# Neighbour gather moved from indirect DMA to an on-chip GpSimd gather, with the first layer's projection and quantile weights re-laid out to match

A Trainium2 kernel in Tile, reviewed for correctness before it was run.

## The reference

~~~python
import numpy as np
import jax
import jax.numpy as jnp
def _softmax(x, axis=-1):
    return jax.nn.softmax(x, axis=axis)
def _gelu(x):
    return jax.nn.gelu(x, approximate=True)
def _silu(x):
    return jax.nn.silu(x)
def _sigmoid(x):
    return jax.nn.sigmoid(x)
def _layernorm(x, axis=-1, eps=1e-5):
    m = jnp.mean(x, axis=axis, keepdims=True)
    v = jnp.var(x, axis=axis, keepdims=True)
    return (x - m) / jnp.sqrt(v + eps)
def _scatter_add(tgt, idx, src, axis=0):
    return tgt.at[idx].add(src)
def _segment_sum(src, seg, n):
    return jax.ops.segment_sum(src, seg, n)
kernel_name = 'mk_adj_resnorm_d2_adj_64_f97448'
def setup_inputs(seed: int = 0):
    np.random.seed(seed)
    _w = jnp.asarray
    def _rec_inputs():
        import jax
        import jax.numpy as jnp
        _gk = jax.random.key(seed)
        x = -0.003407 + 1.001 * jax.random.normal(jax.random.fold_in(_gk, 1), (16, 1024, 64), jnp.float32)
        _a = jax.random.bernoulli(jax.random.fold_in(_gk, 2), 0.0078125, (16, 1024, 1024))
        _a = jnp.logical_or(_a, jnp.swapaxes(_a, -1, -2))
        _a = jnp.logical_or(_a, jnp.eye(1024, dtype=bool))
        _af = _a.astype(jnp.float32)
        adj = _af
        _nm = jnp.ones((16, 1024), dtype=bool)
        nodemask = _nm
        return x, adj, nodemask
    x, adj, nodemask = _rec_inputs()
    def _L0_gnn_setup():
        import jax, jax.numpy as jnp
        import numpy as np
        TAUS = [0.25, 0.5, 0.75]
        QWEIGHTS = [0.25, 0.5, 0.25]
        T_THRESH = 10
        K_DIL = 2
        EPS_GIN = 0.0
        def _dilate_adj(adj, mask):
            B, N, _ = adj.shape
            eye = jnp.eye(N, dtype=bool)
            adj_ = jnp.where(eye[None], 1.0, adj)
            nb = (adj_ > 0) & (~eye)[None]
            m = nb.sum(-1)
            rank = jnp.cumsum(nb, axis=-1) - 1
            skip = jnp.where(m > T_THRESH, (m + K_DIL - 1) // K_DIL, 1)
            do_dil = (skip > 1) & mask
            removed = nb & do_dil[..., None] & ((rank + 1) % skip[..., None] == 0)
            rem = removed | jnp.swapaxes(removed, 1, 2)
            return jnp.where(rem, 0.0, adj_)
        def _weighted_nanquantile_agg(x, valid):
            B, N, C = x.shape
            big = jnp.finfo(x.dtype).max / 4
            vals = jnp.where(valid[..., None], x[:, None, :, :], big)
            sv = jnp.sort(vals, axis=2)
            m = valid.sum(-1)
            mf = m.astype(x.dtype)
            def gather(idx):
                idxb = jnp.broadcast_to(idx[:, :, None, None], (B, N, 1, C))
                return jnp.take_along_axis(sv, idxb, axis=2)[:, :, 0, :]
            agg = jnp.zeros_like(x)
            for tau, wt in zip(TAUS, QWEIGHTS):
                pos = jnp.clip(tau * (mf - 1.0), 0.0)
                lo = jnp.floor(pos).astype(jnp.int32)
                hi = jnp.ceil(pos).astype(jnp.int32)
                frac = (pos - lo.astype(x.dtype))[..., None]
                q = gather(lo) * (1.0 - frac) + gather(hi) * frac
                agg = agg + wt * q
            return jnp.where((m > 0)[..., None], agg, 0.0)
        key = jax.random.key(seed)
        k0, k1, k2, k3 = jax.random.split(key, 4)
        B, N, C, H, CO = (4, 512, 64, 128, 64)
        x = jax.random.normal(k0, (B, N, C), dtype=jnp.float32)
        u = jax.random.uniform(k1, (B, N, N))
        a = (u < 0.03).astype(jnp.float32)
        adj = jnp.maximum(a, jnp.swapaxes(a, 1, 2))
        mask = jnp.broadcast_to(jnp.arange(N) < N - 32, (B, N))
        W1 = jax.random.normal(k2, (C, H), dtype=jnp.float32) * (1.0 / np.sqrt(C))
        b1 = jnp.zeros((H,), dtype=jnp.float32)
        W2 = jax.random.normal(k3, (H, CO), dtype=jnp.float32) * (1.0 / np.sqrt(H))
        b2 = jnp.zeros((CO,), dtype=jnp.float32)
        return {'x': x, 'adj': adj, 'mask': mask, 'W1': W1, 'b1': b1, 'W2': W2, 'b2': b2}
    _L0_gnn_all = _L0_gnn_setup()
    _L0_gnn_in = {k: v for k, v in _L0_gnn_all.items() if k in ('W1', 'b1', 'W2', 'b2', )}
    del _L0_gnn_all
    def _L1_gnn_setup():
        import jax, jax.numpy as jnp
        import numpy as np
        B, N, H = (4, 512, 64)
        key = jax.random.key(seed)
        ks = jax.random.split(key, 11)
        s = 0.05
        return {'t': jnp.float32(0.5), 'h': jax.random.normal(ks[0], (B, N, H), dtype=jnp.float32), 'adjacency': jax.random.uniform(ks[1], (B, N, N), dtype=jnp.float32), 'W1': jax.random.normal(ks[2], (2 * H, H), dtype=jnp.float32) * s, 'b1': jax.random.normal(ks[3], (H,), dtype=jnp.float32) * s, 'W2': jax.random.normal(ks[4], (H, H), dtype=jnp.float32) * s, 'b2': jax.random.normal(ks[5], (H,), dtype=jnp.float32) * s, 'E1': jax.random.normal(ks[6], (2 * H, H), dtype=jnp.float32) * s, 'be1': jax.random.normal(ks[7], (H,), dtype=jnp.float32) * s, 'E2': jax.random.normal(ks[8], (H, 1), dtype=jnp.float32) * s, 'be2': jax.random.normal(ks[9], (1,), dtype=jnp.float32) * s}
    _L1_gnn_all = _L1_gnn_setup()
    _L1_gnn_in = {k: v for k, v in _L1_gnn_all.items() if k in ('t', 'W1', 'b1', 'W2', 'b2', 'E1', 'be1', 'E2', 'be2', )}
    del _L1_gnn_all
    return {
        "x": x,
        "adj": adj,
        "nodemask": nodemask,
        "L0_gnn_W1": _L0_gnn_in["W1"],
        "L0_gnn_b1": _L0_gnn_in["b1"],
        "L0_gnn_W2": _L0_gnn_in["W2"],
        "L0_gnn_b2": _L0_gnn_in["b2"],
        "L1_gnn_t": _L1_gnn_in["t"],
        "L1_gnn_W1": _L1_gnn_in["W1"],
        "L1_gnn_b1": _L1_gnn_in["b1"],
        "L1_gnn_W2": _L1_gnn_in["W2"],
        "L1_gnn_b2": _L1_gnn_in["b2"],
        "L1_gnn_E1": _L1_gnn_in["E1"],
        "L1_gnn_be1": _L1_gnn_in["be1"],
        "L1_gnn_E2": _L1_gnn_in["E2"],
        "L1_gnn_be2": _L1_gnn_in["be2"],
    }
def reference(x, adj, nodemask, L0_gnn_W1, L0_gnn_b1, L0_gnn_W2, L0_gnn_b2, L1_gnn_t, L1_gnn_W1, L1_gnn_b1, L1_gnn_W2, L1_gnn_b2, L1_gnn_E1, L1_gnn_be1, L1_gnn_E2, L1_gnn_be2):
    import jax
    import jax.numpy as jnp
    def _L0_gnn_ref(x, adj, mask, W1, b1, W2, b2):
        import jax, jax.numpy as jnp
        import numpy as np
        TAUS = [0.25, 0.5, 0.75]
        QWEIGHTS = [0.25, 0.5, 0.25]
        T_THRESH = 10
        K_DIL = 2
        EPS_GIN = 0.0
        def _dilate_adj(adj, mask):
            B, N, _ = adj.shape
            eye = jnp.eye(N, dtype=bool)
            adj_ = jnp.where(eye[None], 1.0, adj)
            nb = (adj_ > 0) & (~eye)[None]
            m = nb.sum(-1)
            rank = jnp.cumsum(nb, axis=-1) - 1
            skip = jnp.where(m > T_THRESH, (m + K_DIL - 1) // K_DIL, 1)
            do_dil = (skip > 1) & mask
            removed = nb & do_dil[..., None] & ((rank + 1) % skip[..., None] == 0)
            rem = removed | jnp.swapaxes(removed, 1, 2)
            return jnp.where(rem, 0.0, adj_)
        def _weighted_nanquantile_agg(x, valid):
            B, N, C = x.shape
            big = jnp.finfo(x.dtype).max / 4
            vals = jnp.where(valid[..., None], x[:, None, :, :], big)
            sv = jnp.sort(vals, axis=2)
            m = valid.sum(-1)
            mf = m.astype(x.dtype)
            def gather(idx):
                idxb = jnp.broadcast_to(idx[:, :, None, None], (B, N, 1, C))
                return jnp.take_along_axis(sv, idxb, axis=2)[:, :, 0, :]
            agg = jnp.zeros_like(x)
            for tau, wt in zip(TAUS, QWEIGHTS):
                pos = jnp.clip(tau * (mf - 1.0), 0.0)
                lo = jnp.floor(pos).astype(jnp.int32)
                hi = jnp.ceil(pos).astype(jnp.int32)
                frac = (pos - lo.astype(x.dtype))[..., None]
                q = gather(lo) * (1.0 - frac) + gather(hi) * frac
                agg = agg + wt * q
            return jnp.where((m > 0)[..., None], agg, 0.0)
        dtp = x.dtype
        adj_d = _dilate_adj(adj, mask)
        agg = _weighted_nanquantile_agg(x, adj_d > 0)
        out = (1.0 + EPS_GIN) * x + agg
        h = jax.nn.relu(jnp.einsum('bnc,ch->bnh', out, W1) + b1)
        y = jnp.einsum('bnh,ho->bno', h, W2) + b2
        return y * mask[..., None].astype(dtp)
    def _L1_gnn_ref(t, h, adjacency, W1, b1, W2, b2, E1, be1, E2, be2):
        import jax, jax.numpy as jnp
        import numpy as np
        B, N, H = (4, 512, 64)
        messages = jnp.einsum('bij,bjh->bih', adjacency, h)
        node_in = jnp.concatenate([h, messages], axis=-1)
        dh = jnp.tanh(node_in @ W1 + b1) @ W2 + b2
        hd = h.shape[-1]
        pi = h @ E1[:hd]
        pj = h @ E1[hd:]
        eh = jnp.tanh(pi[:, :, None, :] + pj[:, None, :, :] + be1)
        edge_updates = (eh @ E2)[..., 0] + be2[0]
        _ = adjacency + edge_updates
        return dh
    x = _layernorm(x + _L0_gnn_ref(x, adj, nodemask, L0_gnn_W1, L0_gnn_b1, L0_gnn_W2, L0_gnn_b2), axis=-1)
    x = _layernorm(x + _L1_gnn_ref(L1_gnn_t, x, adj, L1_gnn_W1, L1_gnn_b1, L1_gnn_W2, L1_gnn_b2, L1_gnn_E1, L1_gnn_be1, L1_gnn_E2, L1_gnn_be2), axis=-1)
    return x
~~~

## The kernel before

This version passed the check below.

~~~python
from contextlib import ExitStack
import concourse.bass as bass
import concourse.tile as tile
from concourse import mybir
from concourse.bass import ds
from concourse.masks import make_identity
from concourse._compat import with_exitstack
F32 = mybir.dt.float32
F16 = mybir.dt.float16
BF16 = mybir.dt.bfloat16
I32 = mybir.dt.int32
U8 = mybir.dt.uint8
AF = mybir.ActivationFunctionType
ALU = mybir.AluOpType
AX = mybir.AxisListType
PSUM = bass.MemoryType.PSUM
P = 128
K = 40
BIG = 8.0e37
OOB = 65536.0
ROUND = 8388608.0
T_THRESH = 10.0
TAUS = ((0.25, 0.25), (0.5, 0.5), (0.75, 0.25))
EPS = 1e-5
@with_exitstack
def kernel_body(
    ctx: ExitStack,
    tc: tile.TileContext,
    x: bass.AP,
    adj: bass.AP,
    nodemask: bass.AP,
    w1a: bass.AP,
    b1a: bass.AP,
    w2a: bass.AP,
    b2a: bass.AP,
    w1b: bass.AP,
    b1b: bass.AP,
    w2b: bass.AP,
    b2b: bass.AP,
    out: bass.AP,
):
    nc = tc.nc
    B, N, C = x.shape
    H = w1a.shape[1]
    NT = N // P
    HALF = N // 2
    HT = NT // 2
    x_rows = x.rearrange("b n c -> (b n) c")
    const = ctx.enter_context(tc.tile_pool(name="const", bufs=1))
    rows = ctx.enter_context(tc.tile_pool(name="rows", bufs=2))
    held = ctx.enter_context(tc.tile_pool(name="held", bufs=NT))
    work = ctx.enter_context(tc.tile_pool(name="work", bufs=2))
    ps_t = ctx.enter_context(tc.tile_pool(name="ps_t", bufs=2, space=PSUM))
    ps_m = ctx.enter_context(tc.tile_pool(name="ps_m", bufs=2, space=PSUM))
    ident = const.tile([P, P], F32, name="ident")
    make_identity(nc, ident)
    ident_h = const.tile([P, P], BF16, name="ident_h")
    nc.vector.tensor_copy(ident_h, ident)
    off_diag = const.tile([P, P], BF16, name="off_diag")
    nc.vector.tensor_scalar(off_diag, ident, -1.0, 1.0, op0=ALU.mult, op1=ALU.add)
    upper = const.tile([P, P], F32, name="upper")
    nc.gpsimd.memset(upper, 1.0)
    nc.gpsimd.affine_select(out=upper, in_=upper, compare_op=ALU.is_ge, fill=0.0, base=0,
                            pattern=[[1, P]], channel_multiplier=-1)
    ones_row = const.tile([P, N], BF16, name="ones_row")
    nc.vector.memset(ones_row, 1.0)
    down = const.tile([P, N], F32, name="down")
    nc.gpsimd.iota(down, pattern=[[-1, N]], base=N, channel_multiplier=0,
                   allow_small_or_imprecise_dtypes=True)
    slot = const.tile([P, K], F32, name="slot")
    nc.gpsimd.iota(slot, pattern=[[1, K]], base=0, channel_multiplier=0,
                   allow_small_or_imprecise_dtypes=True)
    big = const.tile([P, 1], F32, name="big")
    nc.vector.memset(big, BIG)
    eps = const.tile([P, 1], F32, name="eps")
    nc.vector.memset(eps, EPS)
    degree = const.tile([P, B * NT], F32, name="degree")
    def row_of(v, n, name):
        t = const.tile([P, n], F32, name=name)
        nc.sync.dma_start(t, bass.AP(tensor=v.tensor, offset=v.offset, ap=[[0, P], [1, n]]))
        return t
    def column_of(v, n, name):
        t = const.tile([n, 1], F32, name=name)
        nc.sync.dma_start(t, v.rearrange("(n o) -> n o", o=1))
        return t
    def matrix_of(v, name):
        t = const.tile(list(v.shape), F32, name=name)
        nc.sync.dma_start(t, v)
        return t
    w1a_s, w2a_s = matrix_of(w1a, "w1a_s"), matrix_of(w2a, "w2a_s")
    w1b_s, w2b_s = matrix_of(w1b, "w1b_s"), matrix_of(w2b, "w2b_s")
    b1a_c, b1b_c = column_of(b1a, H, "b1a_c"), column_of(b1b, C, "b1b_c")
    b2a_r, b2b_r = row_of(b2a, C, "b2a_r"), row_of(b2b, C, "b2b_r")
    mask = const.tile([P, B * NT], F32, name="mask")
    mask_u8 = const.tile([B * NT, P], U8, name="mask_u8")
    nc.sync.dma_start(mask_u8, nodemask.rearrange("b (t p) -> (b t) p", p=P))
    mask_f = const.tile([B * NT, P], F32, name="mask_f")
    nc.vector.tensor_scalar(mask_f, mask_u8, 0.0, None, op0=ALU.not_equal)
    mask_p = ps_m.tile([P, 512], F32, name="mask_p", tag="m")
    nc.tensor.transpose(mask_p[:, :B * NT], mask_f, ident[:B * NT, :B * NT])
    nc.scalar.copy(mask, mask_p[:, :B * NT])
    def bcast(v, n):
        return v[:, :, None].to_broadcast([v.shape[0], v.shape[1], n])
    def load_x(b):
        t = work.tile([P, NT, C], F32, name="x_s")
        nc.sync.dma_start(t, x[b].rearrange("(t p) c -> p t c", p=P))
        return t
    def dilate(adj_b, mask_b):
        adj_t = work.tile([P, NT, N], F32, name="adj_t", bufs=1)
        kept, removed = [], []
        for t in range(NT):
            blk = slice(t * P, (t + 1) * P)
            a = rows.tile([P, N], F32, name="a", bufs=3)
            nc.sync.dma_start(a, adj_b[blk, :])
            for h in range(2):
                p = ps_t.tile([P, HT, P], F32, name="p_adj", tag="ta")
                for j in range(HT):
                    col = (h * HT + j) * P
                    nc.tensor.transpose(p[:, j, :], a[:, col:col + P], ident)
                nc.scalar.copy(adj_t[:, h * HT:(h + 1) * HT, blk], p)
            nb = rows.tile([P, N], BF16, name="nb")
            nc.vector.tensor_scalar(nb, a, 0.0, None, op0=ALU.is_gt)
            nc.vector.tensor_mul(nb[:, blk], nb[:, blk], off_diag)
            rank = rows.tile([P, N], F16, name="rank", bufs=1)
            nc.vector.tensor_tensor_scan(rank, ones_row, nb, 0.0, op0=ALU.mult, op1=ALU.add)
            s = rows.tile([P, 6], F32, name="s", bufs=3)
            m, skip, do, t1, t2 = (s[:, i:i + 1] for i in range(5))
            nc.vector.tensor_copy(m, rank[:, N - 1:N])
            nc.vector.tensor_scalar(skip, m, 0.5, 0.25, op0=ALU.mult, op1=ALU.add)
            nc.vector.tensor_scalar(skip, skip, ROUND, -ROUND, op0=ALU.add, op1=ALU.add)
            nc.vector.tensor_scalar(do, m, T_THRESH, mask_b[:, t:t + 1], op0=ALU.is_gt, op1=ALU.mult)
            nc.vector.tensor_scalar(t1, skip, 1.0, do, op0=ALU.add, op1=ALU.mult)
            nc.vector.tensor_scalar(t1, t1, -1.0, None, op0=ALU.add)
            nc.vector.tensor_scalar(t2, skip, 2.0, 1.0, op0=ALU.mult, op1=ALU.add)
            nc.vector.tensor_scalar(t2, t2, do, -1.0, op0=ALU.mult, op1=ALU.add)
            hit = rows.tile([P, N], BF16, name="hit", bufs=1)
            nc.vector.tensor_scalar(hit, rank, t1, None, op0=ALU.is_equal)
            nc.vector.scalar_tensor_tensor(hit, rank, t2, hit, op0=ALU.is_equal, op1=ALU.add)
            r = held.tile([P, N], BF16, name="removed")
            nc.vector.tensor_mul(r, hit, nb)
            k = held.tile([P, N], BF16, name="kept")
            nc.vector.tensor_sub(k, nb, r)
            removed.append(r)
            kept.append(k)
        return adj_t, kept, removed
    def neighbours(t, kept, removed, deg):
        blk = slice(t * P, (t + 1) * P)
        p = ps_t.tile([P, N], BF16, name="p_rem", tag="tr")
        for j in range(NT):
            nc.tensor.transpose(p[:, j * P:(j + 1) * P], removed[j][:, blk], ident_h)
        v = rows.tile([P, N], BF16, name="valid")
        nc.vector.scalar_tensor_tensor(v, p, 0.5, kept[t], op0=ALU.is_lt, op1=ALU.mult, accum_out=deg)
        nc.vector.tensor_add(v[:, blk], v[:, blk], ident_h)
        nc.vector.tensor_scalar(deg, deg, 1.0, None, op0=ALU.add)
        return v
    def layer_norm(s, dst):
        st = work.tile([P, 3, NT], F32, name="ln_st")
        nc.vector.tensor_reduce(st[:, 0], s, AX.X, ALU.add)
        nc.vector.tensor_scalar(st[:, 0], st[:, 0], 1.0 / C, None, op0=ALU.mult)
        nc.vector.tensor_sub(s, s, bcast(st[:, 0], C))
        sq = work.tile([P, NT, C], F32, name="ln_sq", bufs=1)
        nc.scalar.activation(sq, s, AF.Square)
        nc.vector.tensor_reduce(st[:, 1], sq, AX.X, ALU.add)
        nc.scalar.activation(st[:, 2], st[:, 1], AF.Sqrt, bias=eps, scale=1.0 / C)
        nc.vector.reciprocal(st[:, 2], st[:, 2])
        nc.vector.tensor_mul(dst, s, bcast(st[:, 2], C))
    def finish(out_b, x_s, mask_b, adj_t, terms):
        p_y = ps_m.tile([P, NT, C], F32, name="p_y", tag="y", bufs=1)
        for h in range(2):
            g_t = work.tile([C, HALF], F32, name="g_t")
            for t in range(HT):
                p = ps_m.tile([P, 512], F32, name="p_g", tag="g", bufs=1)
                todo = terms(h * HT + t)
                for i, term in enumerate(todo):
                    nc.tensor.matmul(p[:C, :P], term, ident, start=(i == 0), stop=(i == len(todo) - 1))
                nc.scalar.copy(g_t[:, t * P:(t + 1) * P], p[:C, :P])
            p = ps_m.tile([P, 512], F32, name="p_h", tag="m")
            nc.tensor.matmul(p[:H, :HALF], w1a_s, g_t, start=True, stop=True)
            h_t = work.tile([H, HALF], F32, name="h_t")
            nc.scalar.activation(h_t, p[:H, :HALF], AF.Relu, bias=b1a_c)
            for t in range(HT):
                nc.tensor.matmul(p_y[:, h * HT + t, :], h_t[:, t * P:(t + 1) * P], w2a_s,
                                 start=True, stop=True)
        y = work.tile([P, NT, C], F32, name="y", bufs=1)
        nc.vector.tensor_add(y, p_y, b2a_r[:, None, :].to_broadcast([P, NT, C]))
        nc.vector.tensor_mul(y, y, bcast(mask_b, C))
        nc.vector.tensor_add(y, y, x_s)
        x1 = work.tile([P, NT, C], F32, name="x1", bufs=1)
        layer_norm(y, x1)
        p_d = ps_m.tile([P, NT, C], F32, name="p_d", tag="y", bufs=1)
        for h in range(2):
            cols = slice(h * HALF, (h + 1) * HALF)
            node_t = work.tile([2 * C, HALF], F32, name="node_t")
            p = ps_m.tile([P, 512], F32, name="p_x", tag="m")
            for t in range(HT):
                nc.tensor.transpose(p[:C, t * P:(t + 1) * P], x1[:, h * HT + t, :], ident)
            nc.scalar.copy(node_t[:C], p[:C, :HALF])
            p = ps_m.tile([P, 512], F32, name="p_msg", tag="m")
            for j in range(NT):
                nc.tensor.matmul(p[C:2 * C, :HALF], x1[:, j, :], adj_t[:, j, cols],
                                 start=(j == 0), stop=(j == NT - 1))
            nc.scalar.copy(node_t[C:], p[C:2 * C, :HALF])
            p = ps_m.tile([P, 512], F32, name="p_z", tag="m")
            nc.tensor.matmul(p[:C, :HALF], w1b_s, node_t, start=True, stop=True)
            z_t = work.tile([C, HALF], F32, name="z_t")
            nc.scalar.activation(z_t, p[:C, :HALF], AF.Tanh, bias=b1b_c)
            for t in range(HT):
                nc.tensor.matmul(p_d[:, h * HT + t, :], z_t[:, t * P:(t + 1) * P], w2b_s,
                                 start=True, stop=True)
        d = work.tile([P, NT, C], F32, name="d", bufs=1)
        nc.vector.tensor_add(d, p_d, b2b_r[:, None, :].to_broadcast([P, NT, C]))
        nc.vector.tensor_add(d, d, x1)
        o = work.tile([P, NT, C], F32, name="o")
        layer_norm(d, o)
        nc.sync.dma_start(out_b.rearrange("(t p) c -> p t c", p=P), o)
    def exchange(dst, src, lo, n, k, j, up):
        s = src[:, lo:lo + n, :].rearrange("p (q k) c -> p q k c", k=k)
        d = dst[:, lo:lo + n, :].rearrange("p (q k) c -> p q k c", k=k)
        ways = ((0, 2, True), (1, 2, False)) if up is None else ((0, 1, up),)
        for first, step, asc in ways:
            if first >= n // k:
                continue
            sv = s[:, first::step].rearrange("p q (m two j) c -> p q m two (j c)", two=2, j=j)
            dv = d[:, first::step].rearrange("p q (m two j) c -> p q m two (j c)", two=2, j=j)
            low, high = (0, 1) if asc else (1, 0)
            nc.vector.tensor_tensor(dv[:, :, :, low], sv[:, :, :, 0], sv[:, :, :, 1], op=ALU.min)
            nc.vector.tensor_tensor(dv[:, :, :, high], sv[:, :, :, 0], sv[:, :, :, 1], op=ALU.max)
    def sort40(a, b):
        cur, oth = a, b
        for k in (2, 4, 8):
            j = k // 2
            while j:
                exchange(oth, cur, 0, 40, k, j, None)
                cur, oth = oth, cur
                j //= 2
        assert cur is a
        for k in (16, 32):
            j = k // 2
            while j:
                exchange(oth, cur, 0, 32, k, j, None if k < 32 else False)
                cur, oth = oth, cur
                j //= 2
        assert cur is b
        nc.vector.tensor_tensor(b[:, 32:40, :], b[:, 0:8, :], a[:, 32:40, :], op=ALU.max)
        nc.vector.tensor_tensor(b[:, 0:8, :], b[:, 0:8, :], a[:, 32:40, :], op=ALU.min)
        for j in (16, 8):
            exchange(oth, cur, 0, 32, 2 * j, j, True)
            cur, oth = oth, cur
        for j in (4, 2, 1):
            exchange(oth, cur, 0, 40, 2 * j, j, True)
            cur, oth = oth, cur
        assert cur is a
    def quantile_weights(deg):
        w = work.tile([P, NT, K], F32, name="qw")
        pos = work.tile([P, NT], F32, name="pos")
        hat = work.tile([P, NT, K], F32, name="hat")
        slots = slot[:, None, :].to_broadcast([P, NT, K])
        for i, (tau, share) in enumerate(TAUS):
            nc.vector.tensor_scalar(pos, deg, -1.0, tau, op0=ALU.add, op1=ALU.mult)
            nc.vector.tensor_sub(hat, slots, bcast(pos, K))
            nc.scalar.activation(hat, hat, AF.Abs)
            nc.scalar.activation(hat, hat, AF.Relu, bias=1.0, scale=-1.0)
            if i == 0:
                nc.vector.tensor_scalar(w, hat, share, None, op0=ALU.mult)
            else:
                nc.vector.scalar_tensor_tensor(w, hat, share, w, op0=ALU.mult, op1=ALU.add)
        return w
    with tc.tile_pool(name="sorts", bufs=2) as sorts:
        for b in range(B):
            own = slice(b * NT, (b + 1) * NT)
            deg = degree[:, own]
            x_s = load_x(b)
            adj_t, kept, removed = dilate(adj[b], mask[:, own])
            key = sorts.tile([P, NT, K], F32, name="key")
            idx = sorts.tile([P, NT, K], I32, name="idx")
            gathered = []
            for t in range(NT):
                v = neighbours(t, kept, removed, deg[:, t:t + 1])
                code = rows.tile([P, N], F32, name="code")
                nc.vector.tensor_mul(code, v, down)
                for r in range(0, K, 8):
                    nc.vector.max(key[:, t, r:r + 8], code)
                    if r + 8 < K:
                        nc.vector.match_replace(code, key[:, t, r:r + 8], code, 0.0)
                skip = rows.tile([P, K], F32, name="skip")
                nc.vector.tensor_scalar(skip, key[:, t], 0.5, OOB, op0=ALU.is_lt, op1=ALU.mult)
                nc.vector.scalar_tensor_tensor(idx[:, t], skip, float((b + 1) * N), key[:, t],
                                               op0=ALU.add, op1=ALU.subtract)
            weights = quantile_weights(deg)
            def terms(t):
                g = sorts.tile([P, K, C], F32, name="g", bufs=3)
                nc.scalar.copy(g.rearrange("p k c -> p (k c)"), big.to_broadcast([P, K * C]))
                for k in range(K):
                    nc.gpsimd.indirect_dma_start(
                        out=g[:, k, :], out_offset=None, in_=x_rows,
                        in_offset=bass.IndirectOffsetOnAxis(ap=idx[:, t, k:k + 1], axis=0),
                        bounds_check=B * N - 1, oob_is_err=False)
                h = sorts.tile([P, K, C], F32, name="h")
                sort40(g, h)
                nc.vector.tensor_mul(h, g, bcast(weights[:, t], C))
                return [x_s[:, t, :]] + [h[:, k, :] for k in range(K)]
            finish(out[b], x_s, mask[:, own], adj_t, terms)
    most = const.tile([P, 1], F32, name="most")
    nc.vector.tensor_reduce(most, degree, AX.X, ALU.max)
    most_p = ps_m.tile([P, 512], F32, name="most_p", tag="m")
    nc.tensor.transpose(most_p[:1, :P], most, ident)
    most_1 = const.tile([1, 1], F32, name="most_1")
    nc.vector.tensor_reduce(most_1, most_p[:1, :P], AX.X, ALU.max)
    most_i = const.tile([1, 1], I32, name="most_i")
    nc.vector.tensor_copy(most_i, most_1)
    largest = nc.values_load(most_i[0:1, 0:1], min_val=0, max_val=N)
    with tc.tile_pool(name="dense", bufs=1) as dense, tc.If(largest > K), tc.For_i(0, B, 1) as b:
        x_s = load_x(b)
        mask_b = dense.tile([P, NT], F32, name="mask_b")
        nc.vector.tensor_copy(mask_b, mask[:, ds(b * NT, NT)])
        adj_t, kept, removed = dilate(adj[b], mask_b)
        deg = dense.tile([P, NT], F32, name="deg")
        val = dense.tile([P, NT, N], BF16, name="val")
        val_t = dense.tile([P, NT, N], BF16, name="val_t")
        for t in range(NT):
            v = neighbours(t, kept, removed, deg[:, t:t + 1])
            nc.vector.tensor_copy(val[:, t], v)
            p = ps_t.tile([P, NT, P], BF16, name="p_val", tag="tr")
            for j in range(NT):
                nc.tensor.transpose(p[:, j, :], v[:, j * P:(j + 1) * P], ident_h)
            nc.scalar.copy(val_t[:, :, t * P:(t + 1) * P], p)
        shift = dense.tile([P, len(TAUS), NT], F32, name="shift")
        for i, (tau, _) in enumerate(TAUS):
            nc.vector.tensor_scalar(shift[:, i], deg, -tau, tau - 1.0, op0=ALU.mult, op1=ALU.add)
        agg = dense.tile([P, NT, C], F32, name="agg")
        with tc.For_i(0, C, 1) as c:
            x_c = dense.tile([P, NT, 1], F32, name="x_c")
            nc.vector.tensor_copy(x_c, x_s[:, :, ds(c, 1)])
            x_r = dense.tile([P, NT, P], F32, name="x_r")
            for h in range(2):
                p = ps_t.tile([P, HT, P], F32, name="p_row", tag="ta")
                for j in range(HT):
                    nc.tensor.transpose(p[:, j, :], x_c[:, h * HT + j, :].to_broadcast([P, P]), ident)
                nc.scalar.copy(x_r[:, h * HT:(h + 1) * HT], p)
            before = dense.tile([P, NT, NT, P], BF16, name="before")
            for k in range(NT):
                x_k = x_c[:, k, :]
                if k:
                    nc.vector.tensor_scalar(before[:, k, :k], x_r[:, :k], x_k, None, op0=ALU.is_gt)
                if k + 1 < NT:
                    nc.vector.tensor_scalar(before[:, k, k + 1:], x_r[:, k + 1:], x_k, None, op0=ALU.is_ge)
                nc.vector.scalar_tensor_tensor(before[:, k, k], x_r[:, k], x_k, upper,
                                               op0=ALU.is_equal, op1=ALU.mult)
                nc.vector.scalar_tensor_tensor(before[:, k, k], x_r[:, k], x_k, before[:, k, k],
                                               op0=ALU.is_gt, op1=ALU.add)
            part = dense.tile([P, NT, 2], F32, name="part")
            for t in range(NT):
                for h in range(2):
                    cols = slice(h * HALF, (h + 1) * HALF)
                    js = slice(h * HT, (h + 1) * HT)
                    p = ps_m.tile([P, 512], F32, name="p_cnt", tag="m")
                    for k in range(NT):
                        nc.tensor.matmul(p[:, :HALF], val_t[:, k, t * P:(t + 1) * P],
                                         before[:, k, js].rearrange("p q j -> p (q j)"),
                                         start=(k == 0), stop=(k == NT - 1))
                    w = dense.tile([P, HALF], F32, name="w", bufs=2)
                    for i, (_, share) in enumerate(TAUS):
                        u = dense.tile([P, HALF], F32, name="u", bufs=2)
                        nc.scalar.activation(u, p[:, :HALF], AF.Abs, bias=shift[:, i, t:t + 1])
                        nc.scalar.activation(u, u, AF.Relu, bias=1.0, scale=-1.0)
                        if i == 0:
                            nc.vector.tensor_scalar(w, u, share, None, op0=ALU.mult)
                        else:
                            nc.vector.scalar_tensor_tensor(w, u, share, w, op0=ALU.mult, op1=ALU.add)
                    nc.vector.tensor_mul(w, w, val[:, t, cols])
                    nc.vector.scalar_tensor_tensor(w, w, 1.0, x_r[:, js].rearrange("p q j -> p (q j)"),
                                                   op0=ALU.mult, op1=ALU.mult,
                                                   accum_out=part[:, t, h:h + 1])
            nc.vector.tensor_add(agg[:, :, ds(c, 1)], part[:, :, 0:1], part[:, :, 1:2])
        finish(out[b], x_s, mask_b, adj_t, lambda t: [x_s[:, t, :], agg[:, t, :]])
_INS = ["x", "adj", "nodemask", "L0_gnn_W1", "L0_gnn_b1", "L0_gnn_W2", "L0_gnn_b2",
        "L1_gnn_W1", "L1_gnn_b1", "L1_gnn_W2", "L1_gnn_b2"]
def kernel(**inputs):
    import numpy as _np
    import concourse.bacc as _bacc
    import concourse.tile as _tile
    from concourse import mybir as _mybir
    from concourse.bass_utils import run_bass_kernel_spmd as _run
    nc = _bacc.Bacc("TRN2", target_bir_lowering=False, num_devices=1)
    arrays, args = {}, []
    for name in _INS:
        a = _np.ascontiguousarray(inputs[name])
        if a.dtype == _np.bool_:
            a = a.view(_np.uint8)
        arrays[f"in_{name}_dram"] = a
        args.append(nc.dram_tensor(f"in_{name}_dram", a.shape, _mybir.dt.from_np(a.dtype), kind="ExternalInput").ap())
    shape = inputs["x"].shape
    args.append(nc.dram_tensor("out_0_dram", shape, _mybir.dt.float32, kind="ExternalOutput").ap())
    with _tile.TileContext(nc) as tc:
        kernel_body(tc, *args)
    r = _run(nc, [arrays], core_ids=[0])
    return r.results[0]["out_0_dram"]
~~~

## The change

The change replaces 40 indirect DMAs per row block with three `indirect_copy` calls that gather from a table of x held in SBUF. Each GpSimd core's 16 partitions hold the 64 channels, four per partition, for every node of the batch, plus one BIG entry for missing neighbours. Sorting then runs on the regrouped layout. A block-of-ones matmul spreads the quantile weights over each core's partitions, and masked copies of W1 project the aggregate straight into the hidden layer's PSUM accumulation.

~~~diff
--- before.py
+++ after.py
@@ -9,16 +9,18 @@
 F16 = mybir.dt.float16
 BF16 = mybir.dt.bfloat16
 I32 = mybir.dt.int32
 U8 = mybir.dt.uint8
+U16 = mybir.dt.uint16
 AF = mybir.ActivationFunctionType
 ALU = mybir.AluOpType
 AX = mybir.AxisListType
 PSUM = bass.MemoryType.PSUM
 P = 128
+G = 8
+R = P // G
 K = 40
 BIG = 8.0e37
-OOB = 65536.0
 ROUND = 8388608.0
 T_THRESH = 10.0
 TAUS = ((0.25, 0.25), (0.5, 0.5), (0.75, 0.25))
 EPS = 1e-5
@@ -44,9 +46,9 @@
     H = w1a.shape[1]
     NT = N // P
     HALF = N // 2
     HT = NT // 2
-    x_rows = x.rearrange("b n c -> (b n) c")
+    E = C // R
     const = ctx.enter_context(tc.tile_pool(name="const", bufs=1))
     rows = ctx.enter_context(tc.tile_pool(name="rows", bufs=2))
     held = ctx.enter_context(tc.tile_pool(name="held", bufs=NT))
     work = ctx.enter_context(tc.tile_pool(name="work", bufs=2))
@@ -69,10 +71,8 @@
                    allow_small_or_imprecise_dtypes=True)
     slot = const.tile([P, K], F32, name="slot")
     nc.gpsimd.iota(slot, pattern=[[1, K]], base=0, channel_multiplier=0,
                    allow_small_or_imprecise_dtypes=True)
-    big = const.tile([P, 1], F32, name="big")
-    nc.vector.memset(big, BIG)
     eps = const.tile([P, 1], F32, name="eps")
     nc.vector.memset(eps, EPS)
     degree = const.tile([P, B * NT], F32, name="degree")
     def row_of(v, n, name):
@@ -88,8 +88,23 @@
         nc.sync.dma_start(t, v)
         return t
     w1a_s, w2a_s = matrix_of(w1a, "w1a_s"), matrix_of(w2a, "w2a_s")
     w1b_s, w2b_s = matrix_of(w1b, "w1b_s"), matrix_of(w2b, "w2b_s")
+    block = const.tile([P, P], F32, name="block")
+    nc.gpsimd.memset(block, 1.0)
+    block_v = block.rearrange("p (g r) -> p g r", r=R)
+    nc.gpsimd.affine_select(out=block_v, in_=block_v, compare_op=ALU.is_ge, fill=0.0, base=0,
+                            pattern=[[-R, G], [0, R]], channel_multiplier=1)
+    nc.gpsimd.affine_select(out=block_v, in_=block_v, compare_op=ALU.is_ge, fill=0.0, base=R - 1,
+                            pattern=[[R, G], [0, R]], channel_multiplier=-1)
+    place = const.tile([P, R], F32, name="place")
+    nc.vector.tensor_reduce(place, ident.rearrange("p (g r) -> p r g", r=R), AX.X, ALU.add)
+    w1a_g = const.tile([P, E, H], F32, name="w1a_g")
+    for g in range(G):
+        nc.sync.dma_start(w1a_g[g * R:(g + 1) * R], w1a.rearrange("(q e) h -> q e h", e=E))
+    w1a_m = const.tile([P, G, E, H], F32, name="w1a_m")
+    for g in range(G):
+        nc.vector.tensor_scalar(w1a_m[:, g], w1a_g, block[:, g * R:g * R + 1], None, op0=ALU.mult)
     b1a_c, b1b_c = column_of(b1a, H, "b1a_c"), column_of(b1b, C, "b1b_c")
     b2a_r, b2b_r = row_of(b2a, C, "b2a_r"), row_of(b2b, C, "b2b_r")
     mask = const.tile([P, B * NT], F32, name="mask")
     mask_u8 = const.tile([B * NT, P], U8, name="mask_u8")
@@ -163,20 +178,33 @@
         nc.vector.tensor_reduce(st[:, 1], sq, AX.X, ALU.add)
         nc.scalar.activation(st[:, 2], st[:, 1], AF.Sqrt, bias=eps, scale=1.0 / C)
         nc.vector.reciprocal(st[:, 2], st[:, 2])
         nc.vector.tensor_mul(dst, s, bcast(st[:, 2], C))
-    def finish(out_b, x_s, mask_b, adj_t, terms):
+    def finish(out_b, x_s, mask_b, adj_t, terms, gathered=None):
         p_y = ps_m.tile([P, NT, C], F32, name="p_y", tag="y", bufs=1)
         for h in range(2):
             g_t = work.tile([C, HALF], F32, name="g_t")
+            agg_g = work.tile([P, HT, R, E], F32, name="agg_g")
             for t in range(HT):
                 p = ps_m.tile([P, 512], F32, name="p_g", tag="g", bufs=1)
                 todo = terms(h * HT + t)
                 for i, term in enumerate(todo):
                     nc.tensor.matmul(p[:C, :P], term, ident, start=(i == 0), stop=(i == len(todo) - 1))
                 nc.scalar.copy(g_t[:, t * P:(t + 1) * P], p[:C, :P])
+                if gathered is not None:
+                    p = ps_m.tile([P, 512], F32, name="p_a", tag="g", bufs=1)
+                    parts = gathered(h * HT + t)
+                    for i, part in enumerate(parts):
+                        nc.tensor.matmul(p[:, :C], ident, part, start=(i == 0), stop=(i == len(parts) - 1))
+                    nc.scalar.copy(agg_g[:, t].rearrange("p r e -> p (r e)"), p[:, :C])
             p = ps_m.tile([P, 512], F32, name="p_h", tag="m")
-            nc.tensor.matmul(p[:H, :HALF], w1a_s, g_t, start=True, stop=True)
+            nc.tensor.matmul(p[:H, :HALF], w1a_s, g_t, start=True, stop=gathered is None)
+            if gathered is not None:
+                p_v = p[:H, :HALF].rearrange("p (t g r) -> p t g r", t=HT, r=R)
+                for g in range(G):
+                    for e in range(E):
+                        nc.tensor.matmul(p_v[:, :, g, :], w1a_m[:, g, e, :], agg_g[:, :, :, e],
+                                         start=False, stop=(g == G - 1 and e == E - 1))
             h_t = work.tile([H, HALF], F32, name="h_t")
             nc.scalar.activation(h_t, p[:H, :HALF], AF.Relu, bias=b1a_c)
             for t in range(HT):
                 nc.tensor.matmul(p_y[:, h * HT + t, :], h_t[:, t * P:(t + 1) * P], w2a_s,
@@ -264,43 +292,60 @@
                 nc.vector.tensor_scalar(w, hat, share, None, op0=ALU.mult)
             else:
                 nc.vector.scalar_tensor_tensor(w, hat, share, w, op0=ALU.mult, op1=ALU.add)
         return w
+    def table_of(x_s, pool):
+        front = pool.tile([P, 2 * N + 1, E], F32, name="table")
+        table = front[:, N:]
+        for h in range(2):
+            for e in range(E):
+                p = ps_t.tile([P, HT, P], F32, name="p_tab", tag="ta")
+                for j in range(HT):
+                    cols = x_s[:, h * HT + j, :].rearrange("p (q e) -> p e q", e=E)[:, e:e + 1, :]
+                    nc.tensor.transpose(p[:, j, :], cols.to_broadcast([P, G, R]), ident)
+                nc.scalar.copy(table[:, h * HALF:(h + 1) * HALF, e], p.rearrange("p j n -> p (j n)"))
+        nc.gpsimd.memset(table[:, N:], BIG)
+        return table.rearrange("p n e -> p (n e)")
     with tc.tile_pool(name="sorts", bufs=2) as sorts:
         for b in range(B):
             own = slice(b * NT, (b + 1) * NT)
             deg = degree[:, own]
             x_s = load_x(b)
+            table = table_of(x_s, sorts)
             adj_t, kept, removed = dilate(adj[b], mask[:, own])
             key = sorts.tile([P, NT, K], F32, name="key")
-            idx = sorts.tile([P, NT, K], I32, name="idx")
-            gathered = []
+            idx = sorts.tile([P, NT, K], U16, name="idx")
             for t in range(NT):
                 v = neighbours(t, kept, removed, deg[:, t:t + 1])
                 code = rows.tile([P, N], F32, name="code")
                 nc.vector.tensor_mul(code, v, down)
                 for r in range(0, K, 8):
                     nc.vector.max(key[:, t, r:r + 8], code)
                     if r + 8 < K:
                         nc.vector.match_replace(code, key[:, t, r:r + 8], code, 0.0)
-                skip = rows.tile([P, K], F32, name="skip")
-                nc.vector.tensor_scalar(skip, key[:, t], 0.5, OOB, op0=ALU.is_lt, op1=ALU.mult)
-                nc.vector.scalar_tensor_tensor(idx[:, t], skip, float((b + 1) * N), key[:, t],
-                                               op0=ALU.add, op1=ALU.subtract)
+                nc.vector.tensor_scalar(idx[:, t], key[:, t], -float(E), float(N * E),
+                                        op0=ALU.mult, op1=ALU.add)
             weights = quantile_weights(deg)
-            def terms(t):
-                g = sorts.tile([P, K, C], F32, name="g", bufs=3)
-                nc.scalar.copy(g.rearrange("p k c -> p (k c)"), big.to_broadcast([P, K * C]))
-                for k in range(K):
-                    nc.gpsimd.indirect_dma_start(
-                        out=g[:, k, :], out_offset=None, in_=x_rows,
-                        in_offset=bass.IndirectOffsetOnAxis(ap=idx[:, t, k:k + 1], axis=0),
-                        bounds_check=B * N - 1, oob_is_err=False)
+            def gathered(t):
+                g = sorts.tile([P, K, C], F32, name="g")
+                for lo, hi in ((0, 14), (14, 28), (28, 40)):
+                    nc.gpsimd.indirect_copy(g[:, lo:hi].rearrange("p k (r e) -> p (k r) e", e=E), table,
+                                            idx[:, t, lo:hi], i_know_this_is_slow=True)
                 h = sorts.tile([P, K, C], F32, name="h")
                 sort40(g, h)
-                nc.vector.tensor_mul(h, g, bcast(weights[:, t], C))
-                return [x_s[:, t, :]] + [h[:, k, :] for k in range(K)]
-            finish(out[b], x_s, mask[:, own], adj_t, terms)
+                spread = sorts.tile([P, K, R], F32, name="spread")
+                nc.gpsimd.tensor_tensor(spread, weights[:, t, :, None].to_broadcast([P, K, R]),
+                                        place[:, None, :].to_broadcast([P, K, R]), op=ALU.mult)
+                for k0 in range(0, K, K // 2):
+                    ks = slice(k0, k0 + K // 2)
+                    p = ps_m.tile([P, 512], F32, name="p_w", tag="m")
+                    nc.tensor.matmul(p[:, :K // 2 * R], block, spread[:, ks].rearrange("p k r -> p (k r)"),
+                                     start=True, stop=True)
+                    nc.vector.tensor_mul(h[:, ks].rearrange("p k (r e) -> p (k r) e", e=E),
+                                         g[:, ks].rearrange("p k (r e) -> p (k r) e", e=E),
+                                         p[:, :K // 2 * R, None].to_broadcast([P, K // 2 * R, E]))
+                return [h[:, k, :] for k in range(K)]
+            finish(out[b], x_s, mask[:, own], adj_t, lambda t: [x_s[:, t, :]], gathered)
     most = const.tile([P, 1], F32, name="most")
     nc.vector.tensor_reduce(most, degree, AX.X, ALU.max)
     most_p = ps_m.tile([P, 512], F32, name="most_p", tag="m")
     nc.tensor.transpose(most_p[:1, :P], most, ident)
~~~

## The check

The check is the build for the chip, then a run in the instruction-level simulator with its race detector on. The run must end, and the outputs must be finite and agree with the reference within bounds. The ways it can end:

A. it passes
B. a data race: two accesses to the same memory (SBUF, PSUM or DRAM) that nothing orders, a PSUM bank conflict among them
C. a semaphore race: a wait that different increments can meet, or an increment or clear that is not ordered with a wait and can change what the wait sees
D. deadlock or hang: instructions wait on each other for ever, whether the build finds the cycle, the simulator stops, or the run times out
E. NaN or inf turns up in an output or on the way
F. wrong values: finite, but they differ from the reference by more than the check allows
G. a read of memory that was never written or still holds another tile's data, or an access out of bounds
H. the build refuses the kernel: no space, an operand or instruction that the hardware rules do not allow, or a check of the builder such as low-precision accumulation
I. the chip stops the program with an error

## The review, before the run

Sizes: B=16, N=1024, C=64, H=128, NT=8, HT=4, K=40, G=8, R=16, E=4.

**SBUF space, the riskiest point.** Bytes per partition, counted as tags times `bufs`:
- `const` was about 11.5K. It gains `w1a_m` (8·4·128·4 = 16384), `w1a_g` (2048), `block` (512) and `place` (64), for about 30.5K.
- `rows`: `a` 3×4096, `nb` 2×2048, `rank` 2048, `hit` 2048, `valid` 2×2048, `code` 2×4096, and small tiles. About 32.9K.
- `held`: two tags × 8 slots × 2048 = 32768.
- `work`: `adj_t` alone is 32768. With `agg_g` (2×1024) the pool is about 73.0K.
- `sorts`: `front = pool.tile([P, 2 * N + 1, E], F32, name="table")` is 2049·16 = 32784 bytes, and `bufs=2` makes 65568. `g` and `h` are 20480 each, `spread` 5120, `key` 2560 and `idx` 1280. About 115.5K.

The sum is about 284,600 bytes. The Trainium skill's SBUF page gives 224 KiB active and about 208 KiB (212,992) usable per partition. The total is above even the 256 KiB address stride.

The same count for the old kernel gives about 204.7K with `sorts` open and about 212.2K with `dense` open. Both just fit, which supports the method.

Dropping one `g` buffer saves only 10240. Removing the unused front half of the table would still leave about 252K.

The second scope overflows too. The four SBUF pools that stay open come to about 169.1K, and `dense` needs about 63.7K (`val`, `val_t` and `before` at 16384 each, plus the rest). That is about 232.9K.

**PSUM.** `ta` and `tr` take two banks each, `m` two, `y` one and `g` one, eight in all. `p_tab`, `p_a` and `p_w` reuse existing tags. `p_w` is 20·16 = 320 fp32, inside a bank. No new bank is needed.

**Accumulation.** `w1a_s @ g_t` opens the whole `p[:H, :HALF]` with `start=True`. The 32 strided matmuls then use `start=False` on columns already written, and the last one closes the group. `p_g` and `p_a` are opened and evacuated in turn in their single slot.

**Indices.** `down` is N−n, so `idx = 4096 − 4·key` gives 4n for a neighbour and 4096 for an empty slot. That is the BIG entry of a table with 4100 elements. All values are exact in fp32 and fit U16. This relies on `indirect_copy` taking element offsets and reading indices partition-first within a core.

**Layout.** Partition 16g+q holds channels 4q to 4q+3. The output `(k r) e` is node r of group g, slot k. `block` is one within a group and `place` is one where p mod 16 = r, so the `block` matmul yields the weight of node (g, r) at slot k on every partition of the group. `w1a_m` keeps only group g's rows, and the column view `(t g r)` matches node order. The algebra holds.

**Initialisation.** `table[:, :N]` is filled for every h and e, and `table[:, N:]` by memset. The first N entries of `front` are never written, but the view passed on starts after them. The three gathers cover all 40 slots of `g`.

**Numerics.** Empty slots sort to the end as BIG and meet weight 0, so they add 0. `sort40` acts per column, so regrouping columns is harmless.

**Ordering.** All new accesses go through pool tiles, so the framework adds the waits. `g` and `h` have two slots each; `g` is released after the multiplies that read it and `h` after its matmuls, and no wait cycle appears.

**Lesser doubts.** `nc.tensor.transpose` receives a three-dimensional broadcast `[P, G, R]`, which a builder shape check might reject. `indirect_copy` may limit the output size per call.

The place that deserves the least trust is the allocation of `front` in the double-buffered `sorts` pool, on top of the enlarged `const` pool.

A 0.08, B 0.01, C 0.01, D 0.02, E 0.01, F 0.03, G 0.03, H 0.80, I 0.01

Forecast: H

## The result

The version was refused by the build.

~~~text
AssertionError: matmul: the stationary operand (lhsT) lowers to [[512, 128], [0, 8], [4, 16]], which must be a [K, M] pattern with exactly one free dimension (got 3 dims including the partition dim); slice or rearrange lhsT so its free dims merge (the compiler back end: "RHS AP can only have one free dimension")
  line 440, in kernel: kernel_body(tc, *args)
  line 313, in kernel_body: table = table_of(x_s, sorts)
  line 304, in table_of: nc.tensor.transpose(p[:, j, :], cols.to_broadcast([P, G, R]), ident)
~~~

## The repair

A later version passed the same check. Against the failing version:

~~~diff
--- before.py
+++ after.py
@@ -98,6 +98,11 @@
                             pattern=[[R, G], [0, R]], channel_multiplier=-1)
     place = const.tile([P, R], F32, name="place")
     nc.vector.tensor_reduce(place, ident.rearrange("p (g r) -> p r g", r=R), AX.X, ALU.add)
+    deal = const.tile([C, E, P], F32, name="deal")
+    for e in range(E):
+        nc.vector.tensor_copy(deal[:, e].rearrange("c (g q) -> c g q", q=R),
+                              ident[:C, :C].rearrange("c (q e) -> c e q", e=E)[:, e:e + 1, :]
+                              .to_broadcast([C, G, R]))
     w1a_g = const.tile([P, E, H], F32, name="w1a_g")
     for g in range(G):
         nc.sync.dma_start(w1a_g[g * R:(g + 1) * R], w1a.rearrange("(q e) h -> q e h", e=E))
@@ -125,7 +130,7 @@
         kept, removed = [], []
         for t in range(NT):
             blk = slice(t * P, (t + 1) * P)
-            a = rows.tile([P, N], F32, name="a", bufs=3)
+            a = rows.tile([P, N], F32, name="a")
             nc.sync.dma_start(a, adj_b[blk, :])
             for h in range(2):
                 p = ps_t.tile([P, HT, P], F32, name="p_adj", tag="ta")
@@ -133,7 +138,7 @@
                     col = (h * HT + j) * P
                     nc.tensor.transpose(p[:, j, :], a[:, col:col + P], ident)
                 nc.scalar.copy(adj_t[:, h * HT:(h + 1) * HT, blk], p)
-            nb = rows.tile([P, N], BF16, name="nb")
+            nb = rows.tile([P, N], BF16, name="nb", bufs=1)
             nc.vector.tensor_scalar(nb, a, 0.0, None, op0=ALU.is_gt)
             nc.vector.tensor_mul(nb[:, blk], nb[:, blk], off_diag)
             rank = rows.tile([P, N], F16, name="rank", bufs=1)
@@ -163,7 +168,7 @@
         p = ps_t.tile([P, N], BF16, name="p_rem", tag="tr")
         for j in range(NT):
             nc.tensor.transpose(p[:, j * P:(j + 1) * P], removed[j][:, blk], ident_h)
-        v = rows.tile([P, N], BF16, name="valid")
+        v = rows.tile([P, N], BF16, name="valid", bufs=1)
         nc.vector.scalar_tensor_tensor(v, p, 0.5, kept[t], op0=ALU.is_lt, op1=ALU.mult, accum_out=deg)
         nc.vector.tensor_add(v[:, blk], v[:, blk], ident_h)
         nc.vector.tensor_scalar(deg, deg, 1.0, None, op0=ALU.add)
@@ -182,8 +187,8 @@
     def finish(out_b, x_s, mask_b, adj_t, terms, gathered=None):
         p_y = ps_m.tile([P, NT, C], F32, name="p_y", tag="y", bufs=1)
         for h in range(2):
-            g_t = work.tile([C, HALF], F32, name="g_t")
-            agg_g = work.tile([P, HT, R, E], F32, name="agg_g")
+            g_t = work.tile([C, HALF], F32, name="g_t", bufs=1)
+            agg_g = work.tile([P, HT, R, E], F32, name="agg_g", bufs=1)
             for t in range(HT):
                 p = ps_m.tile([P, 512], F32, name="p_g", tag="g", bufs=1)
                 todo = terms(h * HT + t)
@@ -209,7 +214,7 @@
             for t in range(HT):
                 nc.tensor.matmul(p_y[:, h * HT + t, :], h_t[:, t * P:(t + 1) * P], w2a_s,
                                  start=True, stop=True)
-        y = work.tile([P, NT, C], F32, name="y", bufs=1)
+        y = work.tile([P, NT, C], F32, name="y_d", bufs=1)
         nc.vector.tensor_add(y, p_y, b2a_r[:, None, :].to_broadcast([P, NT, C]))
         nc.vector.tensor_mul(y, y, bcast(mask_b, C))
         nc.vector.tensor_add(y, y, x_s)
@@ -235,10 +240,10 @@
             for t in range(HT):
                 nc.tensor.matmul(p_d[:, h * HT + t, :], z_t[:, t * P:(t + 1) * P], w2b_s,
                                  start=True, stop=True)
-        d = work.tile([P, NT, C], F32, name="d", bufs=1)
+        d = work.tile([P, NT, C], F32, name="y_d", bufs=1)
         nc.vector.tensor_add(d, p_d, b2b_r[:, None, :].to_broadcast([P, NT, C]))
         nc.vector.tensor_add(d, d, x1)
-        o = work.tile([P, NT, C], F32, name="o")
+        o = work.tile([P, NT, C], F32, name="o", bufs=1)
         layer_norm(d, o)
         nc.sync.dma_start(out_b.rearrange("(t p) c -> p t c", p=P), o)
     def exchange(dst, src, lo, n, k, j, up):
@@ -294,17 +299,19 @@
                 nc.vector.scalar_tensor_tensor(w, hat, share, w, op0=ALU.mult, op1=ALU.add)
         return w
     def table_of(x_s, pool):
-        front = pool.tile([P, 2 * N + 1, E], F32, name="table")
-        table = front[:, N:]
+        table = pool.tile([P, N + 1, E], F32, name="table", bufs=1)
         for h in range(2):
+            p = ps_t.tile([P, HT, P], F32, name="p_tab", tag="ta")
+            for j in range(HT):
+                nc.tensor.transpose(p[:C, j, :], x_s[:, h * HT + j, :], ident)
+            x_t = pool.tile([C, HALF], F32, name="x_t", bufs=1)
+            nc.scalar.copy(x_t, p[:C].rearrange("p j n -> p (j n)"))
             for e in range(E):
-                p = ps_t.tile([P, HT, P], F32, name="p_tab", tag="ta")
-                for j in range(HT):
-                    cols = x_s[:, h * HT + j, :].rearrange("p (q e) -> p e q", e=E)[:, e:e + 1, :]
-                    nc.tensor.transpose(p[:, j, :], cols.to_broadcast([P, G, R]), ident)
-                nc.scalar.copy(table[:, h * HALF:(h + 1) * HALF, e], p.rearrange("p j n -> p (j n)"))
+                p = ps_m.tile([P, 512], F32, name="p_e", tag="m")
+                nc.tensor.matmul(p[:, :HALF], deal[:, e], x_t, start=True, stop=True)
+                nc.scalar.copy(table[:, h * HALF:(h + 1) * HALF, e], p[:, :HALF])
         nc.gpsimd.memset(table[:, N:], BIG)
-        return table.rearrange("p n e -> p (n e)")
+        return table
     with tc.tile_pool(name="sorts", bufs=2) as sorts:
         for b in range(B):
             own = slice(b * NT, (b + 1) * NT)
@@ -316,7 +323,7 @@
             idx = sorts.tile([P, NT, K], U16, name="idx")
             for t in range(NT):
                 v = neighbours(t, kept, removed, deg[:, t:t + 1])
-                code = rows.tile([P, N], F32, name="code")
+                code = rows.tile([P, N], F32, name="code", bufs=1)
                 nc.vector.tensor_mul(code, v, down)
                 for r in range(0, K, 8):
                     nc.vector.max(key[:, t, r:r + 8], code)
@@ -330,9 +337,9 @@
                 for lo, hi in ((0, 14), (14, 28), (28, 40)):
                     nc.gpsimd.indirect_copy(g[:, lo:hi].rearrange("p k (r e) -> p (k r) e", e=E), table,
                                             idx[:, t, lo:hi], i_know_this_is_slow=True)
-                h = sorts.tile([P, K, C], F32, name="h")
+                h = sorts.tile([P, K, C], F32, name="h", bufs=1)
                 sort40(g, h)
-                spread = sorts.tile([P, K, R], F32, name="spread")
+                spread = sorts.tile([P, K, R], F32, name="spread", bufs=1)
                 nc.gpsimd.tensor_tensor(spread, weights[:, t, :, None].to_broadcast([P, K, R]),
                                         place[:, None, :].to_broadcast([P, K, R]), op=ALU.mult)
                 for k0 in range(0, K, K // 2):
@@ -403,9 +410,9 @@
                         nc.tensor.matmul(p[:, :HALF], val_t[:, k, t * P:(t + 1) * P],
                                          before[:, k, js].rearrange("p q j -> p (q j)"),
                                          start=(k == 0), stop=(k == NT - 1))
-                    w = dense.tile([P, HALF], F32, name="w", bufs=2)
+                    w = dense.tile([P, HALF], F32, name="w")
                     for i, (_, share) in enumerate(TAUS):
-                        u = dense.tile([P, HALF], F32, name="u", bufs=2)
+                        u = dense.tile([P, HALF], F32, name="u")
                         nc.scalar.activation(u, p[:, :HALF], AF.Abs, bias=shift[:, i, t:t + 1])
                         nc.scalar.activation(u, u, AF.Relu, bias=1.0, scale=-1.0)
                         if i == 0:
~~~

## Which parts matter

Each of these was run through the same check:

- the repair without its part at lines 128 to 136 (from `a = rows.tile([P, N], F32, name="a", bufs=3)`) of the failing version: was refused by the build ("ValueError: Not enough space for pool "sorts" with 54.28125 kb per partition, max_allocated=0 in MemoryType.SB. There was 53.71875 kb per partition left /   Pool allocated at kernel.py:315 /   line 447, in kernel: kernel_body(tc, *args)")
- the repair without its part at lines 166 to 186 (from `v = rows.tile([P, N], BF16, name="valid")`) of the failing version: was refused by the build ("ValueError: Not enough space for pool "dense" with 58.25 kb per partition, max_allocated=0 in MemoryType.SB. There was 54.71875 kb per partition left /   Pool allocated at kernel.py:364 /   line 447, in kernel: kernel_body(tc, *args)")
- the repair without its part at lines 212 to 241 (from `y = work.tile([P, NT, C], F32, name="y", bufs=1)`) of the failing version: was refused by the build ("ValueError: Not enough space for pool "dense" with 58.25 kb per partition, max_allocated=0 in MemoryType.SB. There was 55.71875 kb per partition left /   Pool allocated at kernel.py:364 /   line 447, in kernel: kernel_body(tc, *args)")
- the repair without its part at lines 333 to 408 (from `h = sorts.tile([P, K, C], F32, name="h")`) of the failing version: was refused by the build ("ValueError: Not enough space for pool "sorts" with 66.78125 kb per partition, max_allocated=0 in MemoryType.SB. There was 59.71875 kb per partition left /   Pool allocated at kernel.py:315 /   line 447, in kernel: kernel_body(tc, *args)")
- only the part of the repair at lines 101 to 101 (from `w1a_g = const.tile([P, E, H], F32, name="w1a_g")`) of the failing version: was refused by the build, as before
- only the part of the repair at lines 128 to 136 (from `a = rows.tile([P, N], F32, name="a", bufs=3)`) of the failing version: was refused by the build, as before

## Why

The refusal comes from the operand of the transpose in `table_of`:

`cols = x_s[:, h * HT + j, :].rearrange("p (q e) -> p e q", e=E)[:, e:e + 1, :]`
`nc.tensor.transpose(p[:, j, :], cols.to_broadcast([P, G, R]), ident)`

A PE transpose computes `in.T @ identity`, so the data is the stationary operand, which is why the message says `lhsT`.

`x_s` is `[P, NT, C]`, 8·64 = 512 elements per partition, giving `[512, 128]`. Fixing `e` leaves 16 values of q at step E = 4, giving `[4, 16]`. `to_broadcast` makes the size-1 middle dimension 8 copies at step 0, giving `[0, 8]`. That is the printed `[[512, 128], [0, 8], [4, 16]]`.

To merge the two free dimensions, the outer step would have to be 4·16 = 64; it is 0. The operand has the right 128 columns, but one step and count cannot describe them. The pattern is the same for every h, e and j, so the first call already fails.

**The cure.** The repair transposes the plain slice `x_s[:, h * HT + j, :]`, with one free dimension of 64, and copies it to `x_t`. It then replicates with `nc.tensor.matmul(p[:, :HALF], deal[:, e], x_t, ...)`. `deal[:, e]` is a contiguous `[C, P]` matrix whose column 16g+q selects channel 4q+e, so partition 16g+q again receives that channel. This step-0 pattern now sits in a Vector copy that builds `deal`, not in a stationary operand. This cures the fault. Adding `deal` alone (the part at line 101) was refused as before, because the old transpose was still there. The `table_of` rewrite alone was not run.

**A second obstacle.** The other hunks mostly save SBUF and do nothing for this message. The part runs show the space is needed. Without the cuts to `a` and `nb`, `sorts` needs 54.28125 kb and 53.71875 are left. Without those to `h`, `spread`, `w` and `u`, it needs 66.78125 against 59.71875. Without those to `valid`, `g_t` and `agg_g`, `dense` needs 58.25 against 54.71875. Without the shared `y_d` and the single `o`, it is 58.25 against 55.71875.

Counted back from these, the failing version's `sorts` needs about 112.8 kb: two tables of 32.03, `g` 20, `h` 20, `spread` 5, `key` 2.5, `idx` 1.25. About 42.7 kb would be left: 59.72, less 19 for the cuts undone, plus 2 for the absent `deal`. A fix of the transpose alone would therefore very probably be refused for space (not run). The halved, single-buffered table belongs to this saving.

**Not settled.** No run isolates `return table` in place of the flattened view, so whether `indirect_copy` would take the flat table is unknown. The cut to `code` was not run alone.

## On a chip

The build stops before any program exists, so nothing shown says what the silicon would do with such an operand. The tool message quotes the compiler back end, "RHS AP can only have one free dimension", so by that text the limit is not only this builder's. The separate space shortage is physical: the Trainium skill's SBUF page gives 224 KiB per partition, about 208 KiB usable.

## The review in hindsight

The letter was right, but the step that decided it was not the first refusal. The review named "the allocation of `front` in the double-buffered `sorts` pool" as the place of least trust. Its arithmetic stands up: about 115.5K for `sorts` and about 63.7K for `dense` agree with the pool sizes in the part runs once the cuts are undone. By that count the shortage was real but second in line; no run of the failing version reached it.

The actual cause sits among the lesser doubts: "`nc.tensor.transpose` receives a three-dimensional broadcast `[P, G, R]`, which a builder shape check might reject." The doubt was left unworked. Writing out the pattern gives steps 0 and 4 with counts 8 and 16, which cannot merge.

The transpose is `in.T @ identity`, so this pattern must be loaded as weights. The passing kernel's broadcast transpose, `x_c[:, h * HT + j, :].to_broadcast([P, P])`, needs only one free dimension, so it gave no precedent for two. Working the doubt through would have shown a stationary operand that needs two free dimensions; that it may have only one is known here from the tool message.

## What to carry to other kernels

When a broadcast or rearranged view is passed to a transpose or as `lhsT`, write its steps and counts and check that all free dimensions merge into one; a step-0 dimension outside a strided run does not. Replication can be put into a constant selection matrix and done by a matmul instead. Separately, when a change adds large tiles to a nearly full SBUF, add up tags times `bufs` for each scope of pools open together, since a kernel can hold several grounds for refusal, and each refused build here reported one.
